# A change to a kernel

A Trainium2 kernel in raw Bass. Each change is traced through the code before it is run; then its result is given, and at the end why.

## The inputs

The reference program's inputs, by name, type and shape:

~~~text
L0_attn_x: float32 [4, 1024, 128]
L0_attn_Wq: float32 [128, 128]
L0_attn_Wk: float32 [128, 128]
L0_attn_Wv: float32 [128, 128]
L0_attn_Wf1: float32 [128, 8]
L0_attn_Wf2: float32 [8, 128]
L0_attn_Wg: float32 [128, 16]
L0_attn_Wo1: float32 [128, 8]
L0_attn_Wo2: float32 [8, 128]
L0_attn_ln_w: float32 [128]
L0_attn_Wout: float32 [128, 128]
L0_ffn_w_router: float32 [16, 128]
L0_ffn_gate_up_proj: float32 [16, 128, 512]
L0_ffn_down_proj: float32 [16, 256, 128]
L0_ffn_w_gate: float32 [256, 128]
L0_ffn_w_up: float32 [256, 128]
L0_ffn_w_down: float32 [128, 256]
~~~

## The kernel

This version passes the check below. Parts that the changes do not touch are left out, as marked.

~~~python
import numpy as np
import concourse.bass as bass
from concourse import mybir
from contextlib import ExitStack
F32 = mybir.dt.float32
I32 = mybir.dt.int32
U32 = mybir.dt.uint32
ALU = mybir.AluOpType
ACT = mybir.ActivationFunctionType
AX = mybir.AxisListType
B, N, D = 4, 1024, 128
H = 16
HD = D // H
C = 32
P = 128
NOUT = (N + 2) // 3
L2 = -(-NOUT // C)
L1 = (N - C * L2) // C
T1 = C * L1
SKIP = (N - NOUT) - T1
NT = L1 + L2
ROWS = 3 * L2
LN_EPS = 1e-5
NORM_EPS = 1e-12
E, F = 16, 256
COLS = P * HD
HALF = COLS // 2
assert T1 + C * L2 == N and SKIP >= 0
U = 2
class Tokens:
    def __init__(self, name, rows, valid):
        self.name, self.rows = name, rows
        self.n = len(rows)
        self.need = (valid - E) // P + E
        self.tiles = -(-self.need // U) * U
        self.groups = [(4 * g, min(4 * g + 4, self.n)) for g in range(-(-self.n // 4))]
class Run:
    def __init__(self, t, first, n, g0, base):
        self.t, self.first, self.n, self.g0, self.base = t, first, n, g0, base
OTHERS = Tokens("others", [j for j in range(ROWS) if j % 3], 2 * B * (N // 3))
MIXED = Tokens("mixed", [j for j in range(ROWS) if j % 3 == 0], B * NOUT)
def row_valid():
    tok = 3 * L2 * (np.arange(P)[:, None] % C) - 3 * SKIP + np.arange(ROWS)[None, :]
    return (tok >= 0) & (tok < N)
def constants():
# ... lines 46 to 62 left out
    parts["prefer"] = np.tile(E - np.arange(E)[None, :], (P, 1))
    parts["steps128"] = np.tile(P * np.arange(OTHERS.n)[None, :], (P, 1))
    parts["tileno"] = np.tile(np.arange(OTHERS.tiles)[None, :], (P, 1))
# ... lines 66 to 70 left out
CONST, AT = constants()
FF, Y, K, PP, VV = range(5)
GROUPS = [(4 * g, min(4 * g + 4, NT)) for g in range(-(-NT // 4))]
QGROUPS = [(4 * g, min(4 * g + 4, L2)) for g in range(-(-L2 // 4))]
NG, NQ = len(GROUPS), len(QGROUPS)
def spread(ap, *shape):
    return ap.to_broadcast([P, *shape])
def build(nc, a, out, xs, ys, scr):
    ctx = ExitStack()
    with ctx:
        def sb(name, shape, dt=F32):
            return ctx.enter_context(nc.sbuf_tensor(name, shape, dt))
        def sem(name):
            return ctx.enter_context(nc.semaphore(name))
        V, S, G, T = nc.vector, nc.scalar, nc.gpsimd, nc.tensor
# ... lines 86 to 117 left out
        lnw = sb("lnw", [P, 1])
        state = sb("state", [P, 2, HALF])
        grown = sb("grown", [P, 3, 2, HALF])
        decayed, work = grown[:, 0], grown[:, 1:3].rearrange("p e h x -> p h e x")
        work_all = grown[:, 1:3].rearrange("p e h x -> p (e h x)")
        uv = sb("uv", [P, 2, 2, HALF])
        ucopy, vterm = uv[:, 0], uv[:, 1]
        mv = sb("mv", [P, NT + L2, 2])
# ... lines 126 to 132 left out
        ps = [ctx.enter_context(nc.psum_tensor(f"ps{i}", [P, 2, HALF], F32)) for i in range(4)]
        bank = [ps[i // 2][:, i % 2, :] for i in range(8)]
        s_cst, s_x, s_xf, s_wa = sem("s_const"), sem("s_x"), sem("s_xf"), sem("s_attn_weights")
        s_zero, s_xfz = sem("s_zeros"), sem("s_xf_zeroed")
        s_st, s_mv, s_sd, s_rs, s_xn = sem("s_stats"), sem("s_mv"), sem("s_std"), sem("s_rstd"), sem("s_xn")
        s_tp, s_xT = sem("s_transposed"), sem("s_xT")
        s_wt, s_wtc, s_wp, s_w = sem("s_wlow_transposed"), sem("s_wlowT"), sem("s_wproduct"), sem("s_wfo")
        s_wge = sem("s_wge")
        s_pj, s_ev, s_sq = sem("s_projected"), sem("s_evicted"), sem("s_ksq")
        s_ss, s_no, s_nm, s_rk, s_rb = sem("s_ss"), sem("s_norm"), sem("s_normmax"), sem("s_rk"), sem("s_rb")
        s_rke = sem("s_rk_spread")
        s_k, s_fk, s_fkk, s_gk = sem("s_k"), sem("s_fk"), sem("s_fkk"), sem("s_gk")
        s_c, s_gc, s_y, s_m, s_p = sem("s_c"), sem("s_gc"), sem("s_y"), sem("s_m"), sem("s_p")
        two = lambda n: [sem(f"{n}{h}") for h in (0, 1)]
        s_state, s_prod, s_red, s_term = two("s_state"), two("s_prod"), two("s_red"), two("s_term")
        s_add, s_dec, s_uc, s_bp, s_ba = two("s_add"), two("s_dec"), two("s_uc"), two("s_bp"), two("s_ba")
        s_usum, s_uterm = two("s_usum"), two("s_uterm")
        s_open, s_bs, s_bc = sem("s_open"), sem("s_bsum"), sem("s_bcopy")
        s_min, s_bin = sem("s_matrices_in"), sem("s_sums_in")
        s_mout, s_bout, s_sout = sem("s_m_out"), sem("s_b_out"), sem("s_s_out")
        s_cm, s_cb, s_ca = sem("s_chain_mul"), sem("s_chain_sums"), sem("s_chain_state")
        s_chout = sem("s_chain_out")
        s_vd, s_q = two("s_vd"), two("s_q")
        s_o, s_og, s_mu, s_od, s_osq, s_dw = (sem("s_o"), sem("s_og"), sem("s_mu"), sem("s_od"), sem("s_osq"),
                                              sem("s_dw"))
        s_var, s_sd2, s_rs2, s_at, s_x1 = sem("s_var"), sem("s_std2"), sem("s_rstd2"), sem("s_at"), sem("s_x1")
        gu = steps[:].rearrange("p a b c -> p (a b c)")[:, 0:E * 2 * F]
        dw = steps[:].rearrange("p a b c -> p (a b c)")[:, E * 2 * F:E * 3 * F]
        wnat = sb("wnat", [P, 7, D])
        wT = sb("wT", [P, 6, P])
        wrT = sb("wrT", [P, E])
        uv_all = uv[:].rearrange("p a b c -> p (a b c)")
        rooms = [early[:, L2 * P:]]
        def take(n, dt=F32):
            k = next(k for k, r in enumerate(rooms) if r.shape[1] >= n)
            piece, rooms[k] = rooms[k][:, 0:n], rooms[k][:, n:]
            return piece if dt == F32 else piece.bitcast(dt)
        fb = {}
        w16, rest = work_all.shape[1] // D, OTHERS.n - work_all.shape[1] // D
# ... lines 172 to 208 left out
        def xT_route(t, g):
            lo, hi = t.groups[g]
            return gateT[:, 0:(hi - lo) * P] if t is OTHERS else work_all[:, lo * P:hi * P]
        def xT_shared(t, g):
            lo, hi = t.groups[g]
            return work_all[:, 0:(hi - lo) * P] if t is OTHERS else work_all[:, lo * P:hi * P]
        at = {OTHERS.name: 4 * P, MIXED.name: MIXED.n * P}
        f_silu = {t.name: work_all[:, at[t.name]:at[t.name] + 4 * P] for t in (OTHERS, MIXED)}
        f_h = {OTHERS.name: work_all[:, 8 * P:16 * P].rearrange("p (k x) -> p k x", k=2),
               MIXED.name: uv_all[:, 0:8 * P].rearrange("p (k x) -> p k x", k=2)}
        left = steps[:].rearrange("p a b c -> p (a b c)")[:, E * 3 * F:L1 * 5 * P]
        assert 4 * U * P <= left.shape[1]
        e_in, e_xT = (left[:, k * 2 * U * P:(k + 1) * 2 * U * P].rearrange("p (b u d) -> p b u d", b=2, u=U)
                      for k in (0, 1))
        e_y = sb("e_y", [P, 2, U, P])
        e_sg = rk[:].rearrange("p (u d) -> p u d", u=U)
        e_h, e_hT = sb("e_h", [P, U, F]), sb("e_hT", [P, U, F])
        b_x, b_h = bank[6][:, 0:U * P], bank[7]
        def b_gu(run, b):
            return (bank[0], bank[1]) if b and run is not RUNS[1] else (bank[4], bank[5])
        def b_y(run):
            return bank[6][:, U * P:] if run is RUNS[1] else bank[2][:, 0:U * P]
        b_gate, b_up, b_tok = (bank[0], bank[2]), (bank[1], bank[3]), bank[7]
        def b_xT(t, g):
            return bank[6] if t is OTHERS else (bank[6], bank[3], bank[0])[g]
        b_rank = {OTHERS.name: (bank[4], bank[5]), MIXED.name: (bank[4], bank[5])}
        s_wf, s_wft, s_wfT = sem("s_ffn_weights"), sem("s_ffn_w_transposed"), sem("s_ffn_wT")
        s_we = sem("s_expert_weights")
        s_xz = sem("s_slots_zeroed")
        s_fst, s_fmv, s_fsd, s_frs, s_fn = (sem("s_f_stats"), sem("s_f_mv"), sem("s_f_std"), sem("s_f_rstd"),
                                            sem("s_f_normed"))
        s_lt, s_lx, s_lg, s_flc = sem("s_r_transposed"), sem("s_r_xT"), sem("s_logits"), sem("s_logits_out")
        s_late, s_shift = sem("s_rows_again"), sem("s_shift")
# ... lines 242 to 252 left out
        SETS = (OTHERS, MIXED)
        GB = {OTHERS.name: 0, MIXED.name: len(OTHERS.groups)}
        TB = {OTHERS.name: 0, MIXED.name: OTHERS.n}
        GA = {OTHERS.name: 0, MIXED.name: len(OTHERS.groups)}
        PARTS = ((0, MIXED.n // 2 + 1), (MIXED.n // 2 + 1, MIXED.n))
        both = OTHERS.tiles // U
        BESIDE = 12
        RUNS = [Run(OTHERS, 0, BESIDE, 0, (0, 0)),
# ... lines 261 to 264 left out
        for lo, hi in GROUPS:
            jobs += [(wqkv[:, 1], lo, hi, K, ACT.Silu), (wqkv[:, 2], lo, hi, VV, ACT.Silu)]
        for lo, hi in QGROUPS:
            jobs.append((wqkv[:, 0], L1 + lo, L1 + hi, None, ACT.Silu))
        for lo, hi in GROUPS:
            jobs += [(wfo[:, 0], lo, hi, FF, ACT.Sigmoid), (wge[:], lo, hi, Y, ACT.Sigmoid)]
        for lo, hi in QGROUPS:
            jobs.append((wfo[:, 1], lo, hi, None, ACT.Sigmoid))
        NJ = len(jobs)
        BEGIN, SHARED_EVERY, PAIRS_FROM, PAIR_EVERY = 3, 5, 33, 3
        NSILU = 2 * NG + NQ
        NOG = len(OTHERS.groups)
        RK_FIRST = 2
        rks, fk_at, fkk_at, gk_at = (early[:, k * 2 * HALF:(k + 1) * 2 * HALF].rearrange("p (b x) -> p b x", b=2)
                                     for k in range(4))
        def at_group(ap, g):
            lo, hi = GROUPS[g]
            return ap[:, g % 2, 0:(hi - lo) * P].rearrange("p (s x) -> p s x", x=P)
        NTP = NG + NQ
        def slot(lo, hi, k):
            return steps[:, lo:hi, k, :]
        def cols(ap, lo, hi):
            return ap[:, lo * P:hi * P].rearrange("p (s x) -> p s x", x=P)
        def psum(b, lo, hi):
            return bank[b][:, 0:(hi - lo) * P].rearrange("p (s x) -> p s x", x=P)
        def rows_of(ap, t, lo, hi):
            if t is MIXED:
                return ap[:, 3 * lo:3 * hi - 2:3, :]
            return ap[:, 3 * lo // 2:3 * hi // 2, :].rearrange("p (r q) d -> p r q d", q=3)[:, :, 1:3, :]
        def tiles_of(ap, t):
            if t is MIXED:
                return ap.rearrange("p (r d) -> p r d", d=D)
            return ap.rearrange("p (r q d) -> p r q d", q=2, d=D)
        def over_pairs(engine, run, pair):
            n = run.n
            looped = (n - 3) // 2 * 2
            with engine.Fori(0, looped // 2) as half:
                i = half * 2
                for k in (0, 1):
                    pair(i, k, 3)
            for k in range(looped, n):
                pair(0, k, n - 1 - k)
        REGION = ((0, L1), (L1, L2))
        def per_col(tile, k, n, h, w):
            x = slice(h * P // 2, (h + 1) * P // 2) if w == HD else slice(0, P)
            ap = steps[:, bass.ds(tile, 1), k:k + n, x].rearrange("p t e x -> p (t e) x")
            return ap.unsqueeze(3).to_broadcast([P, n, P * 4 // w, w])
        def wide(ap, w):
            return ap.rearrange("p (e x w) -> p e x w", e=1, w=w)
        def routed(t):
            return (xs[t.name].rearrange("(m p) d -> p m d", p=P), ys[t.name].rearrange("(m p) d -> p m d", p=P))
        def middle_rows(b):
            n = 3 * SKIP
            return out[b, ROWS - n:(C - 1) * ROWS - n:3, :].rearrange("(g r) d -> g r d", r=L2)
        def pairs_in_out(engine, run):
            x_in, y_out = routed(run.t)
            def load(i, k):
                if type(i) is not int or i + k >= 2:
                    engine.wait_ge(s_et, i + (k + run.g0 - 1))
                elif run.g0:
                    engine.wait_ge(s_et, run.g0)
                engine.dma_start(e_in[:, k % 2], x_in[:, bass.ds(i * U + (k + run.first) * U, U), :]
                             ).then_inc(s_ei[k % 2], 16)
            def pair(i, k, ahead):
                if ahead > 2:
                    load(i, k + 3)
                engine.wait_ge(s_eo, i + (k + run.g0 + 2))
                engine.dma_start(y_out[:, bass.ds(i * U + (k + run.first) * U, U), :], e_y[:, k % 2]
                             ).then_inc(s_ew[k % 2], 16)
# ... lines 334 to 337 left out
        def _(sp):
# ... lines 339 to 345 left out
            for b in range(B):
# ... lines 347 to 351 left out
                last = N - ((C - 1) * ROWS - n)
                sp.dma_start(xf[g0 + C - 1:g0 + C, 0:last, :], a["x"][b:b + 1, N - last:, :]).then_inc(s_xf, 16)
            sp.wait_ge(s_zero, 2)
            sp.wait_ge(s_xn, NT + L2)
            for t in SETS:
                sp.dma_start(xs[t.name].rearrange("(m p) d -> p m d", p=P),
                             zeros[:, 0:D].unsqueeze(1).to_broadcast([P, t.tiles + 1, D])).then_inc(s_xz, 16)
                sp.dma_start(ys[t.name][t.tiles * P:, :], zeros[:, 0:D]).then_inc(s_xz, 16)
            for r in (0, 1):
                if r:
                    for h in (0, 1):
                        sp.wait_ge(s_state[h], L1 + 1)
                        sp.wait_ge(s_bp[h], L1 + 1)
                    sp.dma_start(gu.rearrange("p (e f) -> p e f", e=E), a["gate_up_proj"].rearrange("e p f -> p e f")
# ... lines 366 to 370 left out
                for h in (0, 1):
                    sp.wait_ge(s_state[h], sum(n + 1 for _, n in REGION[:r + 1]))
                sp.dma_start(scr["m"][r].rearrange("(b p) x -> p b x", p=P),
                             state[:].rearrange("p a (b x) -> p (a b) x", b=B // 2)).then_inc(s_mout, 16)
# ... lines 375 to 396 left out
            def load_one(i):
                sp.wait_ge(s_et, i + run.g0)
                sp.dma_start(e_in[:, 0], x_in[:, bass.ds((i + run.first) * U, U), :]).then_inc(s_ei[0], 16)
            def store_one(i):
                sp.wait_ge(s_eo, i + (run.g0 + 2))
                sp.dma_start(y_out[:, bass.ds((i + run.first) * U, U), :], e_y[:, 0]).then_inc(s_ew[0], 16)
# ... lines 403 to 414 left out
            for b in range(B):
                g0 = b * C
                sp.dma_start(out[b:b + 1, 1:ROWS - n, :], xf[g0:g0 + 1, n + 1:, :]).then_inc(s_out, 16)
                for q in (1, 2):
                    sp.dma_start(out[b, ROWS - n + q:(C - 1) * ROWS - n:3, :].rearrange("(g r) d -> g r d", r=L2),
                                 xf[g0 + 1:g0 + C - 1, q::3, :]).then_inc(s_out, 16)
                    sp.dma_start(out[b:b + 1, N - last + q:N:3, :],
                                 xf[g0 + C - 1:g0 + C, q:last:3, :]).then_inc(s_out, 16)
            for part, (lo, hi) in enumerate(PARTS):
                sp.wait_ge(s_fin, 2 + part)
# ... lines 425 to 430 left out
        def _(act):
# ... lines 432 to 442 left out
            act.wait_ge(s_wt, 1)
            S.activation(wlowT[:], bank[7][0:HD, 0:2 * P].rearrange("p (a b) -> p a b", a=2), ACT.Copy).then_inc(s_wtc, 1)
            act.wait_ge(s_wp, 1)
            S.activation(wfo[:], bank[7][:, 0:2 * D].rearrange("p (a b) -> p a b", a=2), ACT.Copy).then_inc(s_w, 1)
            act.wait_ge(s_wft, 1)
            S.activation(wT[:, 0:4], bank[6].rearrange("p (k x) -> p k x", k=4), ACT.Copy).then_inc(s_wfT, 1)
            S.activation(wT[:, 4:6], bank[7][:, 0:2 * P].rearrange("p (k x) -> p k x", k=2), ACT.Copy).then_inc(s_wfT, 1)
            S.activation(wrT[:], bank[7][:, 2 * P:2 * P + E], ACT.Copy).then_inc(s_wfT, 1)
            act.wait_ge(s_mv, NT)
            act.wait_ge(s_zero, 2)
# ... lines 453 to 455 left out
            def copy_xT(n):
                lo, hi = (GROUPS + QGROUPS)[n]
                act.wait_ge(s_tp, n + 1)
                S.activation(cols(xnT if n < NG else xaT, lo, hi), psum(n % 2, lo, hi), ACT.Copy).then_inc(s_xT, 1)
            def route_xT(t, g):
                lo, hi = t.groups[g]
                act.wait_ge(s_lt, GB[t.name] + g + 1)
                S.activation(xT_route(t, g), b_xT(t, g)[:, 0:(hi - lo) * P], ACT.Copy).then_inc(s_lx, 1)
            def logits_out(t):
                act.wait_ge(s_lg, 1 + (t is MIXED))
                S.activation(fb[t.name]["lg"], b_tok[:, 0:t.n * E], ACT.Copy).then_inc(s_flc, 1)
            def score(t):
                act.wait_ge(s_mx, 1 + (t is MIXED))
                S.activation(fb[t.name]["score"], fb[t.name]["mx"], ACT.Sigmoid).then_inc(s_score, 1)
            def row_std(t):
                q = fb[t.name]
                act.wait_ge(s_fmv, TB[t.name] + t.n)
                S.activation(q["rstd"][:], q["mv"][:, :, 1], ACT.Sqrt, bias=eps[:]).then_inc(s_fsd, 1)
            def norm_rows(t, dst, lo, hi, done):
                q = fb[t.name]
                for j in range(lo, hi):
                    S.activation(dst[j], xf[:, t.rows[j]], ACT.Identity, bias=q["shift"][:, j:j + 1],
                                 scale=q["rstd"][:, j:j + 1]).then_inc(done, 1)
            def evict(j):
                _, lo, hi, k, func = jobs[j]
                act.wait_ge(s_pj, j + 1)
                if k is None:
                    dst = cols(qT, lo - L1, hi - L1) if func == ACT.Silu else cols(gateT, lo, hi)
                else:
                    dst = slot(lo, hi, k)
                S.activation(dst, psum(2 + j % 4, lo, hi), func).then_inc(s_ev, 1)
                if k == K:
                    act.wait_ge(s_ev, j + 1)
                    S.activation(slot(lo, hi, PP), slot(lo, hi, K), ACT.Square).then_inc(s_sq, 1)
# ... lines 490 to 499 left out
            def spread_rk(g):
                lo, hi = GROUPS[g]
                act.wait_ge(s_rk, 1 + (g >= RK_FIRST))
                if g >= 2:
                    act.wait_ge(s_rb, g - 1)
                S.activation(at_group(rks, g).rearrange("p s (h i) -> p (s h) i", i=HD),
                             rk[:, lo * H:hi * H].unsqueeze(2).to_broadcast([P, (hi - lo) * H, HD]),
                             ACT.Copy).then_inc(s_rke, 1)
            for g in range(NG):
                evict(NSILU + 2 * g)
# ... lines 510 to 521 left out
            def shared(t):
                for g, (lo, hi) in enumerate(t.groups):
                    n, w = GA[t.name] + g, (hi - lo) * P
                    if t is OTHERS:
                        act.wait_ge(s_ft, n + 1)
                        S.activation(xT_shared(t, g), b_xT(t, g)[:, 0:w], ACT.Copy).then_inc(s_fx, 1)
                    for k in (0, 1):
                        act.wait_ge(s_fgu, 2 * n + k + 1)
                        if n or k:
                            act.wait_ge(s_fh, 2 * n + k)
                        S.activation(f_silu[t.name][:, 0:w], b_gate[k][:, 0:w], ACT.Silu).then_inc(s_fsg, 1)
            act.sem_inc(s_uc[0], 1)
            act.sem_inc(s_uc[1], 1)
            for r, (_, n) in enumerate(REGION):
                base = r * L1
                with act.Fori(0, n) as i:
                    for h in (1, 0):
                        act.wait_ge(s_uterm[h], i + (base + 1))
                        act.wait_ge(s_bp[h], i + (base + 1))
                        S.activation(ucopy[:, h], bank[2 * h + 1], ACT.Copy).then_inc(s_uc[h], 1)
                for h in (0, 1):
                    act.wait_ge(s_bp[h], base + n + 1)
                act.wait_ge(s_bs, 2 * r + 2)
                S.activation(ucopy, ps[2][:], ACT.Copy).then_inc(s_bc, 1)
                if r == 0:
                    logits_out(OTHERS)
                    norm_rows(OTHERS, late, 0, OTHERS.n, s_late)
                    score(OTHERS)
                    act.wait_ge(s_bout, 16)
            act.wait_ge(s_bout, 32)
            def copy_x(run, i, k, b):
                act.wait_ge(s_et, i + (k + run.g0 + 1))
                S.activation(e_xT[:, b], b_x.rearrange("p (u d) -> p u d", u=U), ACT.Copy).then_inc(s_ex, 1)
            def silu(run, i, k, u, b):
                act.wait_ge(s_eg, i * U + ((k + run.g0) * U + u + 1))
                if type(i) is not int or i + k + run.g0:
                    act.wait_ge(s_eh, i * U + ((k + run.g0 - 1) * U + u + 1))
                S.activation(e_sg[:, u], b_gu(run, b)[u][:, 0:F], ACT.Silu).then_inc(s_es, 1)
            def copy_h(run, i, k):
                act.wait_ge(s_eht, i + (k + run.g0 + 1))
                S.activation(e_hT[:], b_h.rearrange("p (u x) -> p u x", u=U), ACT.Copy).then_inc(s_ehc, 1)
            def copy_y(run, i, k, b, written):
                act.wait_ge(s_ey, i + (k + run.g0 + 1))
                act.wait_ge(s_ew[b], written)
                S.activation(e_y[:, b], b_y(run).rearrange("p (u d) -> p u d", u=U), ACT.Copy).then_inc(s_eo, 1)
            def pairs(run):
                def pair(i, k, ahead):
                    if ahead:
                        silu(run, i, k + 1, 0, (k + 1) % 2)
                    copy_h(run, i, k)
                    if ahead:
                        silu(run, i, k + 1, 1, (k + 1) % 2)
                    if ahead > 1:
                        copy_x(run, i, k + 2, k % 2)
                    copy_y(run, i, k, k % 2, i * 8 + 16 * (k // 2 + 1 + run.base[k % 2]))
# ... lines 577 to 586 left out
            def v_term(i, h):
                act.wait_ge(s_red[h], i + NT)
                tile = i + L1
                if h and type(i) is not int:
                    act.reg_add(turn, turn, 1)
                    tile = act.snap(turn, min_val=L1, max_val=NT - 1)
                for v in range(4):
                    ins = S.activation(vterm[:, h].rearrange("p (x v) -> p x v", v=4)[:, :, v],
                                       steps[:, bass.ds(tile, 1), VV, :].rearrange("p a x -> p (a x)"),
                                       ACT.Copy, scale=c["diag8"][:, 4 * h + v:4 * h + v + 1])
                ins.then_inc(s_vd[h], 1)
            def step(i, begins, ends, more=True):
                if ends:
                    for u in range(U):
# ... lines 601 to 635 left out
            for j in range(MIXED.n):
                S.activation(q["scaled"][j], q["rows"][j], ACT.Copy, scale=q["score"][:, j:j + 1]).then_inc(s_sc, 1)
            shared(MIXED)
            pairs(RUNS[2])
# ... lines 640 to 642 left out
            for b in range(B):
                g0 = b * C
                act.dma_start(out[b:b + 1, 0:1, :], xf[g0:g0 + 1, n:n + 1, :]).then_inc(s_ends, 16)
                act.dma_start(out[b:b + 1, N - last:N:3, :], xf[g0 + C - 1:g0 + C, 0:last:3, :]).then_inc(s_ends, 16)
        def pool_tt(dst, src, tile, k, h, w):
            tile = G.snap(tile)
            return G.tensor_tensor(wide(dst, w), wide(src, w), per_col(tile, k, 1, h, w), ALU.mult)
        @block.gpsimd
        def _(pool):
# ... lines 652 to 655 left out
            G.tensor_copy(wge[:].rearrange("p (h i) -> p h i", i=HD),
                          wgs[:].unsqueeze(2).to_broadcast([P, H, HD])).then_inc(s_wge, 1)
            def scatter_tile(t, j):
                q = fb[t.name]
                pool.wait_ge(s_sc, TB[t.name] + j + 1)
                G.indirect_dma_start(xs[t.name], bass.IndirectOffsetOnAxis(ap=q["idx"][:, j:j + 1].bitcast(U32), axis=0),
                                     q["scaled"][j], None).then_inc(s_scat[t.name], 16)
            def scatter(t):
                pool.wait_ge(s_xz, 64)
                pool.wait_ge(s_idx, 1 + (t is MIXED))
                for j in range(t.n):
                    scatter_tile(t, j)
            def gather(t, pairs):
                q = fb[t.name]
                for k in (0, 1):
                    pool.wait_ge(s_ew[k], 16 * (pairs[k] + 1))
                for j in range(t.n):
                    G.indirect_dma_start(q["back"][:, j * D:(j + 1) * D], None, ys[t.name],
                                         bass.IndirectOffsetOnAxis(ap=q["idx"][:, j:j + 1].bitcast(U32), axis=0)
                                         ).then_inc(s_gat[t.name][int(t is MIXED and j >= PARTS[1][0])], 16)
            def last_p(g):
                lo, hi = GROUPS[g]
                pool.wait_ge(s_m, g + 1)
                G.tensor_tensor(slot(lo, hi, PP), slot(lo, hi, PP), slot(lo, hi, Y), ALU.add).then_inc(s_p, 1)
            for g, (lo, hi) in enumerate(GROUPS):
                pool.wait_ge(s_k, g + 1)
                pool.wait_ge(s_ev, NSILU + 2 * g + 2)
                if g >= 2:
                    pool.wait_ge(s_y, g - 1)
                G.tensor_tensor(at_group(fk_at, g), slot(lo, hi, FF), slot(lo, hi, K), ALU.mult).then_inc(s_fk, 1)
                pool.wait_ge(s_fk, g + 1)
                G.tensor_tensor(at_group(fkk_at, g), at_group(fk_at, g), slot(lo, hi, K), ALU.mult).then_inc(s_fkk, 1)
                if g >= 2:
                    last_p(g - 2)
            last_p(NG - 2)
            last_p(NG - 1)
            for h in (0, 1):
                pool.sem_inc(s_bp[h], 1)
            for r, (_, n) in enumerate(REGION):
                base = r * L1
                last = base + n - 1
                def v_times_u(h, tile, n):
                    pool.wait_ge(s_uc[h], n + 1)
                    pool.wait_ge(s_ba[h], n)
                    pool_tt(vterm[:, h], ucopy[:, h], tile, VV, h, HD).then_inc(s_bp[h], 1)
                def add_u_term(h, step):
                    pool.wait_ge(s_uterm[h], step)
                    G.tensor_tensor(decayed[:, h], decayed[:, h], work[:, h, 1], ALU.add).then_inc(s_add[h], 1)
                with pool.Fori(1, n) as i:
                    for h in (1, 0):
                        add_u_term(h, i + base)
                    for h in (1, 0):
                        v_times_u(h, (i * -1) + (last + 1), i + base)
                for h in (1, 0):
                    add_u_term(h, base + n)
                for h in (1, 0):
                    v_times_u(h, base, base + n)
            first = NT + 2
            pool.wait_ge(s_xz, 64)
            pool.wait_ge(s_idx, 1)
            for m in range(1, 2 * C):
                r, i = (m - 1) // C, (m - 1) % C
                pool.wait_ge(s_bin, 32 * (r + 1))
                if m > 2:
                    pool.wait_ge(s_ca, m - 2 + (m - 3) // C + 1)
                G.tensor_copy(ch_pr[:, m % 2, :, :, HD], ch_b[r][:, :, i, :]).then_inc(s_cb, 1)
                if m <= OTHERS.n:
# ... lines 723 to 736 left out
            with pool.Fori(0, L2) as i:
                tile = i + L1
                for h in (0, 1):
                    pool.wait_ge(s_state[h], i + (first + 1))
                    if h:
                        pool.reg_add(turn, turn, 1)
                        tile = pool.snap(turn, min_val=L1, max_val=NT - 1)
                    pool_tt(decayed[:, h], state[:, h], tile, FF, h, 4).then_inc(s_dec[h], 1)
                for h in (0, 1):
                    pool.wait_ge(s_state[h], i + (first + 2))
                    G.tensor_tensor(qs[:, bass.ds(i, 1), h].rearrange("p s x v -> p (s x) v"),
                                    state[:, h].rearrange("p (x v) -> p x v", v=4),
# ... lines 749 to 757 left out
        def _(dve):
            chained = [0]
            def link(ins):
                chained[0] += 1
                ins.then_inc(s_link, 1)
                dve.wait_ge(s_link, chained[0])
            def row_stats(t):
                q, t0 = fb[t.name], TB[t.name]
                if t is MIXED:
                    dve.wait_ge(s_x1, L2)
                for j, row in enumerate(t.rows):
                    V.bn_stats(q["stats"][:, j], xf[:, row]).then_inc(s_fst, 1)
                for j in range(t.n):
                    dve.wait_ge(s_fst, t0 + j + 1)
                    V.bn_aggr(q["mv"][:, j], q["stats"][:, j]).then_inc(s_fmv, 1)
            def row_norm(t):
                q, m = fb[t.name], t is MIXED
                dve.wait_ge(s_fsd, 1 + m)
                V.reciprocal(q["rstd"][:], q["rstd"][:]).then_inc(s_frs, 1)
                dve.wait_ge(s_frs, 1 + m)
                for j, row in enumerate(t.rows):
                    V.tensor_scalar(q["rows"][j], xf[:, row], q["mv"][:, j, 0:1], q["rstd"][:, j:j + 1], ALU.subtract,
                                    ALU.mult).then_inc(s_fn, 1)
            def route(t):
# ... lines 782 to 796 left out
                link(V.tensor_tensor(oh, prefer, q["mw"].unsqueeze(2).to_broadcast(full), ALU.is_equal))
                V.tensor_tensor(oh, oh, c["valid_" + t.name].unsqueeze(2).to_broadcast(full), ALU.mult).then_inc(s_oh, 1)
                V.memset(r_one, 1.0).then_inc(s_link, 1)
                V.memset(r_keep, 1.0).then_inc(s_link, 1)
# ... lines 801 to 829 left out
            def shared_h(t, g, k):
                lo, hi = t.groups[g]
                n, w = GA[t.name] + g, (hi - lo) * P
                dve.wait_ge(s_fsg, 2 * n + k + 1)
                if n and not k:
                    dve.wait_ge(s_fy, n)
                V.tensor_tensor(f_h[t.name][:, k, 0:w], f_silu[t.name][:, 0:w], b_up[k][:, 0:w], ALU.mult).then_inc(s_fh, 1)
            def shared_add(t, g):
                lo, hi = t.groups[g]
                dve.wait_ge(s_fy, GA[t.name] + g + 1)
                V.tensor_tensor(rows_of(xf, t, lo, hi), rows_of(xf, t, lo, hi), tiles_of(b_tok[:, 0:(hi - lo) * D], t),
                                ALU.add).then_inc(s_fa, 1)
            def gate(run, i, k, b):
                if type(i) is not int or i + k + run.g0:
                    dve.wait_ge(s_eht, i + (k + run.g0))
                for u in range(U):
                    dve.wait_ge(s_es, i * U + ((k + run.g0) * U + u + 1))
                    V.tensor_tensor(e_h[:, u], e_sg[:, u], b_gu(run, b)[u][:, F:], ALU.mult).then_inc(s_eh, 1)
# ... lines 848 to 884 left out
            def y_and_p(g):
                lo, hi = GROUPS[g]
                dve.wait_ge(s_c, g + 1)
                V.tensor_tensor(slot(lo, hi, PP), slot(lo, hi, Y), psum(1, lo, hi), ALU.mult).then_inc(s_gc, 1)
                V.tensor_tensor(at_group(gk_at, g), slot(lo, hi, Y), slot(lo, hi, K), ALU.mult).then_inc(s_gk, 1)
                dve.wait_ge(s_gk, g + 1)
                dve.wait_ge(s_gc, g + 1)
                V.scalar_tensor_tensor(slot(lo, hi, Y), at_group(fk_at, g), -1.0, slot(lo, hi, Y), ALU.mult,
                                       ALU.mult).then_inc(s_y, 1)
                V.tensor_tensor(slot(lo, hi, PP), slot(lo, hi, PP), at_group(gk_at, g), ALU.mult).then_inc(s_m, 1)
            for g, (lo, hi) in enumerate(GROUPS):
                dve.wait_ge(s_rb, g + 1)
                V.tensor_tensor(slot(lo, hi, K), slot(lo, hi, K), psum(0, lo, hi), ALU.mult).then_inc(s_k, 1)
                if g >= 2:
                    y_and_p(g - 2)
            y_and_p(NG - 2)
            y_and_p(NG - 1)
            def products(h, tile, ready, w):
                dve.wait_ge(s_state[h], ready)
                st = state[:, h].unsqueeze(1).to_broadcast([P, 2, HALF]).rearrange("p e (x w) -> p e x w", w=w)
                V.tensor_tensor(work[:, h].rearrange("p e (x w) -> p e x w", w=w), st, per_col(tile, Y, 2, h, w),
                                ALU.mult).then_inc(s_prod[h], 1)
            def grow(h, tile, ready):
                dve.wait_ge(s_state[h], ready)
                st = bank[2 * h].unsqueeze(1).to_broadcast([P, 3, HALF]).rearrange("p e (x w) -> p e x w", w=HD)
                V.tensor_tensor(grown[:, :, h].rearrange("p e (x w) -> p e x w", w=HD), st, per_col(tile, FF, 3, h, HD),
                                ALU.mult).then_inc(s_prod[h], 1)
            def update(h, tile, done, w, used=None):
                terms = ps[h][:].rearrange("p e (x w) -> p e x w", w=w)
                dve.wait_ge(s_red[h], done)
                V.tensor_tensor(terms, terms, per_col(tile, K, 2, h, w), ALU.mult).then_inc(s_term[h], 1)
                dve.wait_ge(s_term[h], done)
                dve.wait_ge(s_dec[h], done - NT)
                V.tensor_tensor(decayed[:, h], ps[h][:, 1], decayed[:, h], ALU.add).then_inc(s_add[h], 1)
                dve.wait_ge(s_add[h], done)
                if used is not None:
                    dve.wait_ge(s_q[h], used)
                V.tensor_tensor(state[:, h], ps[h][:, 0], decayed[:, h], ALU.add).then_inc(s_state[h], 1)
            dve.wait_ge(s_ev, NJ)
            for r, (first, n) in enumerate(REGION):
                base = r * L1
                if r:
                    route(OTHERS)
                else:
                    dve.wait_ge(s_p, NG)
                for h in (0, 1):
                    V.tensor_copy(bank[2 * h].rearrange("p (x w) -> p x w", w=HD),
                                  c["diag8"].unsqueeze(1).to_broadcast([P, P // 2, HD])).then_inc(s_state[h], 1)
                last = base + n - 1
                r0 = base + r + 1
                def u_term(h, tile, step):
                    dve.wait_ge(s_usum[h], step)
                    V.tensor_tensor(wide(work[:, h, 1], HD), wide(ps[h][:, 1], HD), per_col(tile, PP, 1, h, HD),
                                    ALU.mult).then_inc(s_uterm[h], 1)
                def y_term(h, tile, step):
                    dve.wait_ge(s_red[h], step)
                    V.tensor_tensor(wide(bank[2 * h], HD), wide(bank[2 * h], HD), per_col(tile, K, 1, h, HD),
                                    ALU.mult).then_inc(s_term[h], 1)
                def next_state(h, step, dst):
                    dve.wait_ge(s_term[h], step)
                    dve.wait_ge(s_add[h], step)
                    V.tensor_tensor(dst, bank[2 * h], decayed[:, h], ALU.add).then_inc(s_state[h], 1)
                for h in (1, 0):
                    grow(h, last, r0)
                with dve.Fori(1, n) as i:
                    tile = (i * -1) + last
                    u_term(1, tile + 1, i + base)
                    y_term(1, tile + 1, i + base)
                    u_term(0, tile + 1, i + base)
                    next_state(1, i + base, bank[2])
                    y_term(0, tile + 1, i + base)
                    grow(1, tile, i + r0)
                    next_state(0, i + base, bank[0])
                    grow(0, tile, i + r0)
                for h in (1, 0):
                    u_term(h, base, base + n)
                    y_term(h, base, base + n)
                if r:
                    dve.wait_ge(s_mout, 16)
                for h in (1, 0):
                    next_state(h, base + n, state[:, h])
            dve.wait_ge(s_score, 1)
            dve.wait_ge(s_late, OTHERS.n)
            dve.wait_ge(s_bs, 4)
            for h in (0, 1):
                dve.wait_ge(s_state[h], NT + 2)
            q = fb[OTHERS.name]
            for j in range(OTHERS.n):
                if j == 4 * HALF // D:
                    dve.wait_ge(s_mout, 32)
                V.tensor_scalar(q["scaled"][j], q["shared"][j], q["score"][:, j:j + 1], None, ALU.mult
                                ).then_inc(s_sc, 1)
            def beside(m):
                if 0 <= m < SHARED_EVERY * NOG:
                    g, at = m // SHARED_EVERY, m % SHARED_EVERY
                    if at in (0, 1):
                        shared_h(OTHERS, g, at)
                    elif at == 3:
                        shared_add(OTHERS, g)
                elif (m - PAIRS_FROM) % PAIR_EVERY == 0 and 0 <= (m - PAIRS_FROM) // PAIR_EVERY < BESIDE:
                    k = (m - PAIRS_FROM) // PAIR_EVERY
                    gate(RUNS[0], 0, k, k % 2)
# ... lines 987 to 989 left out
            for r, n in ((0, C), (1, C - 1)):
# ... lines 991 to 995 left out
                for i in range(n):
                    m = r * C + i + 1
                    dve.wait_ge(s_ca, m + r)
                    V.tensor_tensor(ch_pr[:, m % 2, :, :, 0:HD], ch_m[r][:, :, i, :].rearrange("p j i -> p i j").unsqueeze(1)
                                    .to_broadcast([P, 4, HD, HD]), ch_s[:, :, i, :].rearrange("p j v -> p v j")
                                    .unsqueeze(2).to_broadcast([P, 4, HD, HD]), ALU.mult).then_inc(s_cm, 1)
                    dve.wait_ge(s_cm, m)
                    dve.wait_ge(s_cb, m)
# ... lines 1004 to 1014 left out
            update(0, L1, NT + 1, 4)
            def step(i, ends):
                products(0, i + L1, i + r0, 4)
                update(1, i + (L1 - 1), i + NT, 4, i)
                if ends:
                    gate(RUNS[1], i, -2, 0)
                products(1, i + L1, i + r0, 4)
                update(0, i + L1, i + (NT + 1), 4, i + 1)
# ... lines 1023 to 1029 left out
            for g, (lo, hi) in enumerate(QGROUPS):
                dve.wait_ge(s_o, g + 1)
                if g == 0:
                    dve.wait_ge(s_state[0], NT + 3 + L2)
                    dve.wait_ge(s_state[1], NT + 3 + L2)
                V.tensor_tensor(cols(og, lo, hi), psum(4 + g, lo, hi), cols(gateT, lo, hi), ALU.mult).then_inc(s_og, 1)
            for g, (lo, hi) in enumerate(QGROUPS):
# ... lines 1037 to 1061 left out
            def pair(i, k, ahead):
                if ahead:
                    gate(RUNS[2], i, k + 1, (k + 1) % 2)
# ... lines 1065 to 1070 left out
        def _(pe):
# ... lines 1072 to 1087 left out
            def transposes_x(n):
                lo, hi = (GROUPS + QGROUPS)[n]
                pe.wait_ge(s_xn, hi + (NT if n >= NG else 0))
                if n >= 2:
                    pe.wait_ge(s_xT, n - 1)
                for s in range(lo, hi):
                    src = xr[:, s] if n < NG else xa[:, s]
                    ins = T.transpose(bank[n % 2][:, (s - lo) * P:(s - lo + 1) * P], src, c["ident"])
                ins.then_inc(s_tp, 1)
            def route_transposes(t, g):
                lo, hi = t.groups[g]
                pe.wait_ge(s_fn, TB[t.name] + hi)
                for j in range(lo, hi):
                    ins = T.transpose(b_xT(t, g)[:, (j - lo) * P:(j - lo + 1) * P], fb[t.name]["rows"][j], c["ident"])
                ins.then_inc(s_lt, 1)
            def logits(t, g):
                lo, hi = t.groups[g]
                pe.wait_ge(s_lx, GB[t.name] + g + 1)
                for j in range(lo, hi):
                    ins = T.matmul(b_tok[:, j * E:(j + 1) * E], xT_route(t, g)[:, (j - lo) * P:(j - lo + 1) * P],
                                   wrT[:], start=True, stop=True)
                if g == len(t.groups) - 1:
                    ins.then_inc(s_lg, 1)
            def rank(t):
                pe.wait_ge(s_oh, 1 + (t is MIXED))
                pe.wait_ge(s_flc, 1 + (t is MIXED))
                ranks, totals = b_rank[t.name]
                T.matmul(ranks[:, 0:t.n * E], c["before"], fb[t.name]["oh"], start=True, stop=True)
                T.matmul(totals[:, 0:t.n * E], c["ones"], fb[t.name]["oh"], start=True, stop=True).then_inc(s_rank, 1)
            def project(j):
                w, lo, hi, k, func = jobs[j]
                if j >= 4:
                    pe.wait_ge(s_ev, j - 3)
                src = xaT if k is None and func == ACT.Sigmoid else xnT
                T.matmul(bank[2 + j % 4][:, 0:(hi - lo) * P], w, src[:, lo * P:hi * P],
                         start=True, stop=True).then_inc(s_pj, 1)
            def head_sum(g):
                lo, hi = GROUPS[g]
                pe.wait_ge(s_fkk, g + 1)
                if g:
                    pe.wait_ge(s_gc, g)
                T.matmul(bank[1][:, 0:(hi - lo) * P], c["block"], fkk_at[:, g % 2, 0:(hi - lo) * P],
                         start=True, stop=True).then_inc(s_c, 1)
            def square_sums(g):
                lo, hi = GROUPS[g]
                pe.wait_ge(s_sq, g + 1)
                for s in range(lo, hi):
                    ins = T.matmul(bank[6][:, s * H:(s + 1) * H], steps[:, s, PP], c["heads"], start=True, stop=True)
                if g == NG - 1:
                    ins.then_inc(s_ss, 1)
            def spread_rk(g):
                lo, hi = GROUPS[g]
                pe.wait_ge(s_rke, g + 1)
                if g:
                    pe.wait_ge(s_k, g)
                for s in range(lo, hi):
                    ins = T.matmul(bank[0][:, (s - lo) * P:(s - lo + 1) * P], rks[:, g % 2, (s - lo) * P:(s - lo + 1) * P],
                                   c["ident"], start=True, stop=True)
                ins.then_inc(s_rb, 1)
# ... lines 1147 to 1181 left out
                def transposes(g):
                    lo, hi = t.groups[g]
                    pe.wait_ge(s_late, hi)
                    for j in range(lo, hi):
                        ins = T.transpose(b_xT(t, g)[:, (j - lo) * P:(j - lo + 1) * P], fb[t.name]["shared"][j], c["ident"])
                    ins.then_inc(s_ft, 1)
# ... lines 1188 to 1201 left out
                    if n:
                        pe.wait_ge(s_fa, n)
                    for j in range(lo, hi):
                        at = (j - lo) * P
                        for k in (0, 1):
                            ins = T.matmul(b_tok[:, at:at + D], f_h[t.name][:, k, at:at + P], wT[:, 4 + k], start=(k == 0),
                                           stop=(k == 1))
                    ins.then_inc(s_fy, 1)
            for h in (0, 1):
                pe.sem_inc(s_ba[h], 1)
            pe.wait_ge(s_zero, 1)
            def sums(h, step):
                pe.wait_ge(s_prod[h], step)
                pe.wait_ge(s_uc[h], step)
                T.matmul(bank[2 * h + 1], c["block"], work[:, h, 1], start=True, stop=True).then_inc(s_usum[h], 1)
                T.matmul(bank[2 * h], c["block"], work[:, h, 0], start=True, stop=True).then_inc(s_red[h], 1)
            for r, (_, n) in enumerate(REGION):
                base = r * L1
                if r:
                    pe.wait_ge(s_bc, 1)
                    pe.wait_ge(s_flc, 1)
                    rank(OTHERS)
                    pe.wait_ge(s_idx, 1)
                pe.wait_ge(s_gc, NG)
                for h in (0, 1):
                    T.matmul(bank[4 + h], zeros[:, 0:P], zeros[:], start=True, stop=False)
                def add_sum(h, n):
                    pe.wait_ge(s_bp[h], n)
                    T.matmul(bank[4 + h], c["ident"], vterm[:, h], start=False, stop=False).then_inc(s_ba[h], 1)
                for h in (1, 0):
                    sums(h, base + 1)
# ... lines 1233 to 1244 left out
            def next_experts(run, i, k):
                for u in range(U):
                    pe.reg_mov(now[u], then[u])
                pe.load(then, fb[run.t.name]["te"][0:1, bass.ds(i * 4 + (k + run.first) * 4, U)])
            def x_transposes(run, i, k, b, loaded):
                pe.wait_ge(s_ei[b], loaded)
                for u in range(U):
                    ins = T.transpose(b_x[:, u * P:(u + 1) * P], e_in[:, b, u], c["ident"])
                ins.then_inc(s_et, 1)
            def gate_up(run, i, k, b, u):
                ex = pe.snap(then[u], min_val=0, max_val=E - 1)
                pe.wait_ge(s_ex, i + (k + run.g0 + 1))
                T.matmul(b_gu(run, b)[u], e_xT[:, b, u], gu[:, bass.ds(ex * (2 * F), 2 * F)],
                         start=True, stop=True).then_inc(s_eg, 1)
            def h_transposes(run, i, k):
                for u in range(U):
                    pe.wait_ge(s_eh, i * U + ((k + run.g0) * U + u + 1))
                    for f in (0, 1):
                        ins = T.transpose(b_h[:, (2 * u + f) * P:(2 * u + f + 1) * P],
                                          e_h[:, u, f * P:(f + 1) * P], c["ident"])
                ins.then_inc(s_eht, 1)
            def down(run, i, k, of):
                ex = [pe.snap(r, min_val=0, max_val=E - 1) for r in of]
                pe.wait_ge(s_eo, i + (k + run.g0 + 1))
                pe.wait_ge(s_ehc, i + (k + run.g0 + 1))
                for u in range(U):
                    for f in (0, 1):
                        ins = T.matmul(b_y(run)[:, u * D:(u + 1) * D], e_hT[:, u, f * P:(f + 1) * P],
                                       dw[:, bass.ds(ex[u] * F + f * D, D)], start=(f == 0), stop=(f == 1))
                ins.then_inc(s_ey, 1)
            def pairs(run):
                def loaded(i, k):
                    return i * 8 + 16 * (k // 2 + 1 + run.base[k % 2])
                def pair(i, k, ahead):
                    if ahead:
                        next_experts(run, i, k + 1)
                        gate_up(run, i, k + 1, (k + 1) % 2, 0)
                    h_transposes(run, i, k)
                    if ahead:
                        gate_up(run, i, k + 1, (k + 1) % 2, 1)
                    if ahead > 1:
                        x_transposes(run, i, k + 2, k % 2, loaded(i, k + 2))
                    down(run, i, k, now if ahead else then)
# ... lines 1288 to 1302 left out
            def forward(i, h):
                pe.wait_ge(s_prod[h], i + (NT + 1))
                T.matmul(bank[2 * h + 1], c["block"], work[:, h, 1], start=True, stop=True)
                T.matmul(bank[2 * h], c["block"], work[:, h, 0], start=True, stop=False)
                pe.wait_ge(s_vd[h], i + 1)
                T.matmul(bank[2 * h], c["block"], vterm[:, h], start=False, stop=True).then_inc(s_red[h], 1)
            def step(i, begins, ends):
                forward(i, 0)
                if begins:
# ... lines 1312 to 1328 left out
            def output(g, channels):
                lo, hi = QGROUPS[g]
                for h in (0, 1):
                    pe.wait_ge(s_q[h], hi + 1)
                for v in channels:
                    ins = T.matmul(psum(4 + g, lo, hi), c["sel"][:, v * P:(v + 1) * P], qs[:, lo:hi, v // 4, :, v % 4],
                                   start=(v == 0), stop=(v == HD - 1))
                if channels[-1] == HD - 1:
                    ins.then_inc(s_o, 1)
# ... lines 1338 to 1370 left out
_NAMES = {
# ... lines 1372 to 1377 left out
def kernel(**inputs):
# ... lines 1379 to 1385 left out
    for short, v in arrays.items():
        aps[short] = nc.dram_tensor(short, v.shape, F32, kind="ExternalInput").ap()
    out = nc.dram_tensor("out", (B, N, D), F32, kind="ExternalOutput").ap()
    xs = {t.name: nc.dram_tensor("xs_" + t.name, ((t.tiles + 1) * P, D), F32).ap() for t in (OTHERS, MIXED)}
    ys = {t.name: nc.dram_tensor("ys_" + t.name, ((t.tiles + 1) * P, D), F32).ap() for t in (OTHERS, MIXED)}
    scr = {"m": [nc.dram_tensor(f"chain_m{r}", (B * P, COLS // B), F32).ap() for r in (0, 1)],
           "b": [nc.dram_tensor(f"chain_b{r}", (B * P, COLS // B), F32).ap() for r in (0, 1)],
           "s": nc.dram_tensor("chain_s", (P * HD, C * 4), F32).ap()}
# ... lines 1394 to 1397 left out
~~~

## The check

Each version is built for the chip and then run in the instruction-level simulator with its race detector on. The run must end, and the outputs must be finite and agree with the reference within bounds. A version can fail by a data race, a semaphore race, a deadlock, NaN or inf, wrong values, a read of memory that it has not written, or a refusal by the build. The simulator fills memory that was never written with NaN and refuses most reads of bytes that still belong to an earlier tile. The race detector takes semaphore waits and drains, with what follows from them, as order. Queue order serves between TensorE's matmuls and transposes, except in the row-tile case below; on another engine it does not order a compute instruction's write after an earlier compute instruction's read, whatever the distance. It also counts as data races, when nothing orders them, two engines on one PSUM bank and 32-partition quadrant, reads included; two matmuls from different row tiles of one tiling mode into one bank and quadrant; and two Pool instructions in which different Q7 cores both read or both write the same 16 partitions, the cores being counted from each operand's start partition. A wait on an engine's compute instruction covers its earlier compute instructions. Most reads of SBUF or PSUM bytes last written under another tensor's name are refused, padding included.

## Change 1, to the kernel above

~~~diff
--- before.py
+++ after.py
@@ -147,6 +147,7 @@
         s_state, s_prod, s_red, s_term = two("s_state"), two("s_prod"), two("s_red"), two("s_term")
         s_add, s_dec, s_uc, s_bp, s_ba = two("s_add"), two("s_dec"), two("s_uc"), two("s_bp"), two("s_ba")
         s_usum, s_uterm = two("s_usum"), two("s_uterm")
+        s_rc, s_rd = sem("s_rows_copied"), sem("s_rows_decayed")
         s_open, s_bs, s_bc = sem("s_open"), sem("s_bsum"), sem("s_bcopy")
         s_min, s_bin = sem("s_matrices_in"), sem("s_sums_in")
         s_mout, s_bout, s_sout = sem("s_m_out"), sem("s_b_out"), sem("s_s_out")
@@ -223,6 +224,7 @@
         e_y = sb("e_y", [P, 2, U, P])
         e_sg = rk[:].rearrange("p (u d) -> p u d", u=U)
         e_h, e_hT = sb("e_h", [P, U, F]), sb("e_hT", [P, U, F])
+        rcopy = e_hT[:].rearrange("p u f -> p (u f)")
         b_x, b_h = bank[6][:, 0:U * P], bank[7]
         def b_gu(run, b):
             return (bank[0], bank[1]) if b and run is not RUNS[1] else (bank[4], bank[5])
@@ -535,6 +537,9 @@
             for r, (_, n) in enumerate(REGION):
                 base = r * L1
                 with act.Fori(0, n) as i:
+                    act.wait_ge(s_state[1], i + (base + r + 1))
+                    act.wait_ge(s_rd, i + base)
+                    S.activation(rcopy, bank[2], ACT.Copy).then_inc(s_rc, 1)
                     for h in (1, 0):
                         act.wait_ge(s_uterm[h], i + (base + 1))
                         act.wait_ge(s_bp[h], i + (base + 1))
@@ -700,10 +705,17 @@
                     pool_tt(vterm[:, h], ucopy[:, h], tile, VV, h, HD).then_inc(s_bp[h], 1)
                 def add_u_term(h, step):
                     pool.wait_ge(s_uterm[h], step)
+                    if h:
+                        pool.wait_ge(s_rd, step)
                     G.tensor_tensor(decayed[:, h], decayed[:, h], work[:, h, 1], ALU.add).then_inc(s_add[h], 1)
+                def decay_rows(tile, n):
+                    pool.wait_ge(s_rc, n + 1)
+                    pool_tt(decayed[:, 1], rcopy, tile, FF, 1, HD).then_inc(s_rd, 1)
+                decay_rows(last, base)
                 with pool.Fori(1, n) as i:
                     for h in (1, 0):
                         add_u_term(h, i + base)
+                    decay_rows((i * -1) + last, i + base)
                     for h in (1, 0):
                         v_times_u(h, (i * -1) + (last + 1), i + base)
                 for h in (1, 0):
@@ -906,9 +918,10 @@
                                 ALU.mult).then_inc(s_prod[h], 1)
             def grow(h, tile, ready):
                 dve.wait_ge(s_state[h], ready)
-                st = bank[2 * h].unsqueeze(1).to_broadcast([P, 3, HALF]).rearrange("p e (x w) -> p e x w", w=HD)
-                V.tensor_tensor(grown[:, :, h].rearrange("p e (x w) -> p e x w", w=HD), st, per_col(tile, FF, 3, h, HD),
-                                ALU.mult).then_inc(s_prod[h], 1)
+                lo = 1 if h else 0
+                st = bank[2 * h].unsqueeze(1).to_broadcast([P, 3 - lo, HALF]).rearrange("p e (x w) -> p e x w", w=HD)
+                V.tensor_tensor(grown[:, lo:, h].rearrange("p e (x w) -> p e x w", w=HD), st,
+                                per_col(tile, FF + lo, 3 - lo, h, HD), ALU.mult).then_inc(s_prod[h], 1)
             def update(h, tile, done, w, used=None):
                 terms = ps[h][:].rearrange("p e (x w) -> p e x w", w=w)
                 dve.wait_ge(s_red[h], done)
@@ -1214,6 +1227,8 @@
                 pe.wait_ge(s_prod[h], step)
                 pe.wait_ge(s_uc[h], step)
                 T.matmul(bank[2 * h + 1], c["block"], work[:, h, 1], start=True, stop=True).then_inc(s_usum[h], 1)
+                if h:
+                    pe.wait_ge(s_rc, step)
                 T.matmul(bank[2 * h], c["block"], work[:, h, 0], start=True, stop=True).then_inc(s_red[h], 1)
             for r, (_, n) in enumerate(REGION):
                 base = r * L1
~~~

### Trace

1. The hunks, in the diff's order.
 - Two semaphores are added, `s_rc` and `s_rd`.
 - `rcopy` views `e_hT`, P x 512 floats, with no new allocation.
 - ACT's region loop gains two waits and a copy `bank[2]` -> `rcopy`, incrementing `s_rc`.
 - Pool gains `decay_rows`, writing `decayed[:, 1]` from `rcopy` and the FF slot and incrementing `s_rd`. `add_u_term(1)` gains a wait on `s_rd`.
 - DVE's `grow(1)` shrinks from three products to two (Y, K). `grow(0)` keeps three.
 - PE's `sums(1)` waits for `s_rc` before it writes `bank[2]`.

2. Constants: NOUT = 342, L2 = 11, L1 = (1024 - 352)//32 = 21, NT = 32. REGION is ((0, 21), (21, 11)). HALF = 512, so one bank is one P x 512 float half. `bank[2]` is `ps[1][:, 0]`, the h = 1 state between steps. It spans all 128 partitions, hence all four quadrants.

3. Do the semaphore counts match? In region 0, DVE's initial copy makes `s_state[1]` 1.
 - ACT trip 0 waits for `s_state[1]` >= 1 and `s_rd` >= 0, and makes `s_rc` 1. Pool's `decay_rows(20, 0)` waits for `s_rc` >= 1 and makes `s_rd` 1.
 - PE's `sums(1, 1)` waits for `s_rc` >= 1 and writes `bank[2]`. `add_u_term(1, 1)` waits for `s_rd` >= 1, then `s_add[1]` rises. `next_state(1, 1)` makes `s_state[1]` 2.
 - ACT trip 1 waits for 2 and `s_rd` >= 1.
 - Middle trip 10: ACT waits for state 11 and `s_rd` >= 10. Pool trip 10 calls `decay_rows(10, 10)`, which waits for `s_rc` >= 11, which ACT trip 10 gives.
 - Last trip 20: ACT waits for state 21, and `decay_rows(0, 20)` makes `s_rd` 21.
 - Region 1 begins with `s_state[1]` = 22 and the initial copy makes 23. ACT waits for 0 + 21 + 1 + 1 = 23 and `s_rd` >= 21. These agree.

4. Can Pool's new wait close a cycle? Before Pool trip i finishes `decay_rows`, ACT must finish trip i - 1, whose copies wait for `s_bp[h]` >= i + base. `s_bp` starts at 1 and i - 1 calls of `v_times_u` precede this in region 0, so it stands at i. Those copies also need `s_uterm[0]` >= i, which Pool's preceding `add_u_term(0, i)` needed already. State i + 1 needs `s_add[1]` >= i, which is issued before `decay_rows`. In these printed lines there is no cycle. PE's loop body is partly left out (1233 to 1244), so its exact order is not known.

5. Is the tile right? `grow(1)` at DVE trip i uses `last - i`. Pool's is `(i * -1) + last`, with the first at `last`. `per_col(tile, FF + 1, 2, 1, HD)` takes Y and K, the old second and third products. `grown[:, 1:, 1]` has two entries, matching `3 - lo` = 2. `pool_tt` with w = 8 gives 64 x 8 = 512 values on both sides. The values stay the same function.

6. Are the SBUF bytes ordered? Pool overwrites `decayed[:, 1]` after `s_rc` n + 1, which follows state n + 1 (n + 2 in region 1), so DVE's `next_state` has finished reading the old value. The addition waits for `s_rd`, which covers Pool's own write-read. `rcopy` is overwritten only after `s_rd` reports the previous Pool read. Its bytes belong to `e_hT`, which ACT writes through that tensor before Pool's first read. All new Pool operands are SBUF, so the PSUM ban does not apply. DVE's shrunk product no longer touches `decayed[:, 1]`.

7. Can SP's `gu` load hit FF slots still in use? `gu` overlays steps columns 0 to 8191, about 12.8 tiles of region 0. SP waits for `s_state[h]` >= 22, and state 22 on h = 1 follows `s_add[1]` 21, which follows `s_rd` 21. The last region 0 FF read is behind it.

8. Now the PSUM side. Does anything separate ACT's read of `bank[2]` from PE and DVE writes? PE's write to `bank[2]` waits for `s_rc`, and `y_term(1)` follows through `s_red[1]`. Region 1's initial `tensor_copy` into `bank[2]` comes after the final `next_state(1)`, which follows `s_red[1]` and so `s_rc`. Writes are closed off.

9. What of reads? DVE's `grow(1)` does `dve.wait_ge(s_state[h], ready)` and then reads `bank[2 * h]` = `bank[2]` for both products. ACT does `act.wait_ge(s_state[1], i + (base + r + 1))` and reads the same `bank[2]`.
 - Trip 0 of region 0: `grow(1, 20, 1)` waits for 1 and ACT waits for 1. Both are released by the same increment.
 - Trip 10: `grow(1, 10, 11)` and ACT's wait for 11 are again released together.
 - Region 1's first: both wait for 23.

10. Could another wait order them? For DVE first, ACT would need `s_prod[1]` or something after it; ACT's other wait, `s_rd` >= i + base, covers only the previous step's Pool read. At trip 0 it is `s_rd` >= 0, no wait at all. For ACT first, `grow(1)` would need `s_rc` or `s_rd`. At the start DVE has only the state wait. In the loop, `next_state(1)` has waited for `s_add[1]` of step i, which implies the previous ACT copy, not the present one. `s_prod[1]` and `s_rc` meet only at PE's `sums(1)`, after both reads. Neither order follows.

11. Are two reads harmless? The Trainium skill's PSUM page says a ScalarE read beside a VectorE read of one bank and quadrant raises `PSUM_COLLISION` and can return wrong data, and the check counts it too. The old ACT copy of `bank[2h + 1]` was held behind `s_uterm[h]`, so behind DVE's read of that bank. The new copy has no such wait on `s_prod[1]`.

12. The only fault found is the unordered ACT and DVE read pair on `bank[2]`, present from the first step and repeated on every one. Counts, tiles, SBUF reuse and values close. It is met before any output is compared, and the forecast is a data race by PSUM bank conflict between `S.activation(rcopy, bank[2], ...)` and `grow(1)`.

Verdict before the run: it fails with a data race (chance of passing: 4 in 100).

### Result

The version failed with a data race.

~~~text
PsumBankConflict: PSUM bank conflict (core 0): Activation READ(ps1) and the earlier DVE READ(ps1) both use PSUM bank 2, partitions 0-31, and nothing orders them: the earlier instruction is DVE instruction #223 and engine Activation is only synchronized with DVE instructions through #222.
Prior Instruction I-2074 : DVE TensorTensor wait:S[s_state1]>=1 out=[dt.float32@grown_set+1536:[[3072, 128], [1024, 2], [1, 512]]] in=[dt.float32@ps1_set:[[1024, 128], [0, 2], [1, 512]], dt.float32@steps_set+12992:[[20480, 128], [128, 2], [1, 64], [0, 8]]] op=AluOpType.mult  update:S[s_prod1]++1
Current Instruction I-516 : ACT Activation wait:S[s_rows_decayed]>=R[Activation_Activation___fori_507_i_snap_510] out=[dt.float32@e_hT_set:[[512, 128], [1, 512]]] in=[dt.float32@ps1_set:[[1024, 128], [1, 512]], 0, 1, 0] func=ActivationFunctionType.Copy  update:S[s_rows_copied]++1
~~~

## Trying a fix

Steps 9 and 10 found it: DVE #223 is `grow(1)`, reading `ps1` bank 2 after `s_state1` >= 1; ACT's I-516 is the `rcopy` copy. A repair must order the two reads; `s_prod[1]` marks the DVE read's completion, so ACT should wait for it.

~~~diff
--- before.py
+++ after.py
@@ -538,5 +538,5 @@
                 base = r * L1
                 with act.Fori(0, n) as i:
-                    act.wait_ge(s_state[1], i + (base + r + 1))
+                    act.wait_ge(s_prod[1], i + (base + 1))
                     act.wait_ge(s_rd, i + base)
                     S.activation(rcopy, bank[2], ACT.Copy).then_inc(s_rc, 1)
~~~

`grow(1)` raises `s_prod[1]` once per step, so i + base + 1 names the present step in both regions and already implies the state. PE's `s_rc` wait keeps the next bank 2 write behind ACT. The new wait needs only `grow(1)`, whose predecessors need earlier ACT trips, so no cycle appears. The remaining risks are PE's left-out loop order and memory likely shared in left-out lines; both look small. Chance of passing: 88 in 100.

The patched version passed the check.

The run confirms that waiting on `s_prod[1]` closes the conflict; the patched version was not run on a chip. It cures the fault: ACT's `rcopy` copy now follows `grow(1)`'s read in every step of both regions. PE's `s_rc` wait remains needed. The patch gives up the overlap of those two reads, which the bank forbids. Step 10's other order, `grow(1)` waiting on `s_rc`, would also order the two reads.

## Why change 1 failed

The deciding rule is that two engines may not use one PSUM bank and quadrant unordered, reads included. The check's text and the skill's PSUM page agree. Before the change ACT did not read `bank[2]` in this loop: DVE alone read it, and PE only wrote it.

A chip would be exposed too: the skill page says ScalarE and VectorE reads that overlap there raise `PSUM_COLLISION` and mostly return wrong data.

The trace in hindsight. Steps 9 and 10 decided it, and they hold: one `s_state[1]` count released both readers, and `s_rd` gave no order between them.

Step 4's absence of a cycle rested partly on PE loop lines left out. The patched version, which keeps the Pool and PE waits and has ACT wait for `s_prod[1]` in place of `s_state[1]`, ran to its end in the simulator. Its pass also bears out steps 5 to 7 on tile choice, `rcopy` reuse and the `gu` overlay.

To carry over. When a change gives a second engine a read of a PSUM bank, look for a wait ordering it against the existing reader on another engine as well as against the writers; two reads of one bank and quadrant by different engines, released by the same increment with no other order between them, are a bank conflict.
